# A change to a kernel

A Trainium2 kernel in raw Bass. Each change is traced through the code before it is run; then its result is given, and at the end why.

## The reference

~~~python
import numpy as np
import jax
import jax.numpy as jnp
def _softmax(x, axis=-1):
    return jax.nn.softmax(x, axis=axis)
def _gelu(x):
    return jax.nn.gelu(x, approximate=True)
def _silu(x):
    return jax.nn.silu(x)
def _sigmoid(x):
    return jax.nn.sigmoid(x)
def _layernorm(x, axis=-1, eps=1e-05):
    m = jnp.mean(x, axis=axis, keepdims=True)
    v = jnp.var(x, axis=axis, keepdims=True)
    return (x - m) / jnp.sqrt(v + eps)
def _scatter_add(tgt, idx, src, axis=0):
    return tgt.at[idx].add(src)
def _segment_sum(src, seg, n):
    return jax.ops.segment_sum(src, seg, n)
kernel_name = 'mk_seq_postln_d1_jaxref_r4_cf2db9'
def setup_inputs(seed: int=0):
    np.random.seed(seed)
    _w = jnp.asarray
    def _L0_attn_setup():
        import jax, jax.numpy as jnp
        import numpy as np
        B, L, D, H = (4, 256, 256, 16)
        HD = D // H
        MAX_LEN = 256
        SCALE = HD ** 0.5
        def _rel_idx(seq_len):
            r = jnp.arange(seq_len)
            dist = r[None, :] - r[:, None]
            return jnp.clip(dist, -MAX_LEN, MAX_LEN) + MAX_LEN
        key = jax.random.key(seed)
        ks = jax.random.split(key, 7)
        sd = 1.0 / np.sqrt(D)
        x = jax.random.normal(ks[0], (B, L, D), dtype=jnp.float32)
        Wq = jax.random.normal(ks[1], (D, D), dtype=jnp.float32) * sd
        Wk = jax.random.normal(ks[2], (D, D), dtype=jnp.float32) * sd
        Wv = jax.random.normal(ks[3], (D, D), dtype=jnp.float32) * sd
        Wo = jax.random.normal(ks[4], (D, D), dtype=jnp.float32) * sd
        pek = jax.random.normal(ks[5], (2 * MAX_LEN + 1, HD), dtype=jnp.float32) / np.sqrt(HD)
        pev = jax.random.normal(ks[6], (2 * MAX_LEN + 1, HD), dtype=jnp.float32) / np.sqrt(HD)
        return {'x': x, 'Wq': Wq, 'Wk': Wk, 'Wv': Wv, 'Wo': Wo, 'pek': pek, 'pev': pev}
    _L0_attn_in = _L0_attn_setup()
    def _L0_ffn_setup():
        import jax, jax.numpy as jnp
        import numpy as np
        DIM = 256
        HIDDEN = 768
        SCALE = 1.0 / 127.0
        def _dequant(w_int, dtype):
            return w_int.astype(dtype) * jnp.asarray(SCALE, dtype)
        key = jax.random.key(seed)
        k_x, k_g, k_u, k_d = jax.random.split(key, 4)
        x = jax.random.normal(k_x, (4, 512, DIM), dtype=jnp.float32)
        w_gate = jax.random.randint(k_g, (HIDDEN, DIM), -127, 128, dtype=jnp.int32)
        w_up = jax.random.randint(k_u, (HIDDEN, DIM), -127, 128, dtype=jnp.int32)
        w_down = jax.random.randint(k_d, (DIM, HIDDEN), -127, 128, dtype=jnp.int32)
        return {'x': x, 'w_gate': w_gate, 'w_up': w_up, 'w_down': w_down}
    _L0_ffn_in = _L0_ffn_setup()
    _d = {'L0_attn_x': _L0_attn_in['x'], 'L0_attn_Wq': _L0_attn_in['Wq'], 'L0_attn_Wk': _L0_attn_in['Wk'], 'L0_attn_Wv': _L0_attn_in['Wv'], 'L0_attn_Wo': _L0_attn_in['Wo'], 'L0_attn_pek': _L0_attn_in['pek'], 'L0_attn_pev': _L0_attn_in['pev'], 'L0_ffn_w_gate': _L0_ffn_in['w_gate'], 'L0_ffn_w_up': _L0_ffn_in['w_up'], 'L0_ffn_w_down': _L0_ffn_in['w_down']}
    _x0 = _d['L0_attn_x']
    _d['L0_attn_x'] = jax.random.normal(jax.random.fold_in(jax.random.key(seed), 1), (16, 1024, 256), dtype=_x0.dtype)
    del _x0
    return _d
def reference(L0_attn_x, L0_attn_Wq, L0_attn_Wk, L0_attn_Wv, L0_attn_Wo, L0_attn_pek, L0_attn_pev, L0_ffn_w_gate, L0_ffn_w_up, L0_ffn_w_down):
    def _L0_attn_ref(x, Wq, Wk, Wv, Wo, pek, pev):
        import jax, jax.numpy as jnp
        import numpy as np
        B, L, D, H = (4, 256, 256, 16)
        HD = D // H
        MAX_LEN = 256
        SCALE = HD ** 0.5
        def _rel_idx(seq_len):
            r = jnp.arange(seq_len)
            dist = r[None, :] - r[:, None]
            return jnp.clip(dist, -MAX_LEN, MAX_LEN) + MAX_LEN
        b, s, _ = x.shape
        def proj(W):
            return (x @ W.T).reshape(b, s, H, HD).transpose(0, 2, 1, 3)
        Q, K, V = (proj(Wq), proj(Wk), proj(Wv))
        scores = jnp.einsum('bhqd,bhkd->bhqk', Q, K) / SCALE
        idx = _rel_idx(s)
        rel_k = pek[idx]
        scores = scores + jnp.einsum('bhqd,qkd->bhqk', Q, rel_k) / SCALE
        causal = jnp.tril(jnp.ones((s, s), dtype=bool))
        scores = jnp.where(causal[None, None], scores, -jnp.inf)
        attn = jax.nn.softmax(scores, axis=-1)
        out = jnp.einsum('bhqk,bhkd->bhqd', attn, V)
        rel_v = pev[idx]
        out = out + jnp.einsum('bhqk,qkd->bhqd', attn, rel_v)
        out = out.transpose(0, 2, 1, 3).reshape(b, s, D)
        return out @ Wo.T
    def _L0_ffn_ref(x, w_gate, w_up, w_down):
        import jax, jax.numpy as jnp
        import numpy as np
        DIM = 256
        HIDDEN = 768
        SCALE = 1.0 / 127.0
        def _dequant(w_int, dtype):
            return w_int.astype(dtype) * jnp.asarray(SCALE, dtype)
        wg = _dequant(w_gate, x.dtype)
        wu = _dequant(w_up, x.dtype)
        wd = _dequant(w_down, x.dtype)
        gate = jnp.einsum('bsd,hd->bsh', x, wg)
        up = jnp.einsum('bsd,hd->bsh', x, wu)
        h = jax.nn.silu(gate) * up
        return jnp.einsum('bsh,dh->bsd', h, wd)
    x = L0_attn_x
    x = _layernorm(x + _L0_attn_ref(x, L0_attn_Wq, L0_attn_Wk, L0_attn_Wv, L0_attn_Wo, L0_attn_pek, L0_attn_pev), axis=-1)
    x = _layernorm(x + _L0_ffn_ref(x, L0_ffn_w_gate, L0_ffn_w_up, L0_ffn_w_down), axis=-1)
    return x
_drawn_inputs = setup_inputs
def setup_inputs(seed=0):
    import zlib
    import numpy as np
    out = dict(_drawn_inputs(seed))
    spreads = {}
    factors = {}
    for name, (base, spread) in spreads.items():
        noise = np.random.default_rng([zlib.crc32(name.encode()), seed]).standard_normal(out[name].shape)
        drawn = base * np.exp(spread * noise) if base else spread * noise
        out[name] = jnp.asarray(drawn.astype(out[name].dtype))
    for name, factor in factors.items():
        out[name] = (out[name] * factor).astype(out[name].dtype)
    return out
~~~

## The kernel

This version passes the check below. Parts that the changes do not touch are left out, as marked.

~~~python
from contextlib import ExitStack
import concourse.bass as bass
from concourse import mybir
ALU = mybir.AluOpType
ACT = mybir.ActivationFunctionType
F32 = mybir.dt.float32
BF16 = mybir.dt.bfloat16
I32 = mybir.dt.int32
AX = mybir.AxisListType
P = 128
HD = 16
MAXD = 256
GRP = 4
CHUNK = 512
CT = CHUNK // P
TERMS_Q = (0, 1, 2, 0, 1, 0)
TERMS_K = (2, 1, 0, 1, 0, 0)
RUNS = ((0, 3, 0), (3, 2, 0), (5, 1, 0)), ((0, 3, 0), (3, 2, 1), (5, 1, 2))
ROWS = HD * len(TERMS_Q)
NEG = -1.0e30
BIG = 3.0e38
EPS = 1e-5
W_SCALE = 1.0 / 127.0
BAND = MAXD + P
ROW = GRP * MAXD
WIDE = ROW + P
def peeled(eng, n, body):
    body(0, True, n == 1)
    if n > 2:
        with eng.Fori(1, n - 1) as i:
            body(i, False, False)
    if n > 1:
        body(n - 1, False, True)
def written_out(n, body):
    for r in range(n):
        body(r, r == 0, r == n - 1)
def project(nc, x, wq, wk, wv, pek, pev, qk_scr, v_scr):
# ... lines 38 to 40 left out
    with ExitStack() as ctx:
        sb = lambda n, s, d=F32: ctx.enter_context(nc.sbuf_tensor(n, s, d))
        ps = lambda n, s: ctx.enter_context(nc.psum_tensor(n, s, F32))
        sem = lambda n: ctx.enter_context(nc.semaphore(n))
# ... lines 45 to 69 left out
        def part(m, i):
            return parts[:, m, i if m < 2 else 2 - i]
        @block.sync
        def _(sp):
# ... lines 74 to 79 left out
            def load(r, j):
                sp.dma_start(x_in[:, j], x[r, j * CHUNK:(j + 1) * CHUNK, :]
                             .rearrange("(t p) d -> p t d", p=P)).then_inc(x_loaded[j], 16)
            load(0, 0)
            load(0, 1)
            def body(r, first, last):
                for j in range(2):
                    if not last:
                        sp.wait_ge(xt_mm, 2 * (2 * r + j) + 2)
                        load(r + 1, j)
                    for m in range(4):
                        sp.wait_ge(lo_ready, 4 * (2 * r + j) + m + 1)
                        for g in range(2):
                            sp.dma_start(qk_scr[m // 2, r * 2 + m % 2, g, :, :, j * CHUNK:(j + 1) * CHUNK]
                                         .rearrange("s p t -> p s t"), parts[g * P // 2:(g + 1) * P // 2, m]) \
                                .then_inc(part_saved[m], 16)
                    for h in range(2):
                        sp.wait_ge(v_ready, 2 * (2 * r + j) + h + 1)
                        for g in range(4):
                            sp.dma_start(
                                v_scr[r * 4 + g, j * CHUNK + h * 2 * P:j * CHUNK + (h + 1) * 2 * P, :]
                                .rearrange("(t p) c -> p t c", p=P),
                                v_out[:, h, :, g * GRP:(g + 1) * GRP, :].rearrange("p t h c -> p t (h c)")) \
                                .then_inc(v_saved[h], 16)
            peeled(sp, n_iter, body)
            for i in range(4):
                sp.wait_ge(part_saved[i], 16 * 4 * n_iter)
            for i in range(2):
                sp.wait_ge(v_saved[i], 16 * 8 * n_iter)
        @block.gpsimd
        def _(pool):
            pool.memset(ident[:, :], 0.0).then_inc(id_zero, 1)
            pool.wait_ge(id_zero, 1)
            pool.affine_select(out=ident[:, :], in_=ident[:, :], compare_op=ALU.not_equal, fill=1.0, base=0,
                               pattern=[[-1, P]], channel_multiplier=1).then_inc(id_ready, 1)
            pool.memset(v_out[:, :, :, :, :], 1.0).then_inc(v_pad, 1)
            def body(r, first, last):
                for j in range(2):
                    for m in range(4):
                        n = 4 * (2 * r + j) + m
                        pool.wait_ge(mid_ready, n + 1)
                        pool.tensor_tensor(part(m, 2), rest[:, m % 2], part(m, 1), ALU.subtract) \
                            .then_inc(lo_ready, 1)
            peeled(pool, n_iter, body)
        @block.tensor
        def _(pe):
            pe.wait_ge(id_ready, 1)
            pe.wait_ge(w_loaded, 16 * 6)
            for i in range(3):
                for c in range(2):
                    n = 2 * i + c
                    if n >= 2:
                        pe.wait_ge(w_ready, n - 1)
                    for t in range(2):
                        mm = pe.transpose(tr_ps[:, n % 2, t * P:(t + 1) * P], w_in[:, i, t, c * P:(c + 1) * P], ident[:, :])
                    mm.then_inc(w_tr, 1)
            pe.wait_ge(w_ready, 6)
            def transposes(r, j):
                pe.wait_ge(x_loaded[j], 16 * (r + 1))
                for c in range(2):
                    for t in range(CT):
                        mm = pe.transpose(tr_ps[:, c, t * P:(t + 1) * P], x_in[:, j, t, c * P:(c + 1) * P], ident[:, :])
                    mm.then_inc(xt_mm, 1)
            transposes(0, 0)
            def body(r, first, last):
                for j in range(2):
                    pe.wait_ge(xt_ready, 2 * (2 * r + j) + 2)
                    for m in range(4):
                        n = 4 * (2 * r + j) + m
                        if m >= 2 or j or not first:
                            pe.wait_ge(full_ready, n - 1)
                        for c in range(2):
                            mm = pe.matmul(pr_ps[:, m % 2], w_t[:, m // 2, c, (m % 2) * P:(m % 2 + 1) * P],
                                           x_t[:, j, c], start=(c == 0), stop=(c == 1))
                        mm.then_inc(pr_mm, 1)
                    if j == 0 or not last:
                        transposes(r + j, 1 - j)
                    for h in range(2):
                        if j or not first:
                            pe.wait_ge(v_ready, 2 * (2 * r + j) + h - 1)
                        for t in range(2):
                            for c in range(2):
                                mm = pe.matmul(v_ps[:, h, t], x_t[:, j, c, (2 * h + t) * P:(2 * h + t + 1) * P],
                                               w_t[:, 2, c], start=(t == 0 and c == 0), stop=(c == 1),
                                               skip_group_check=True)
                        mm.then_inc(v_mm, 1)
            peeled(pe, n_iter, body)
        @block.scalar
        def _(act):
            for n in range(6):
                act.wait_ge(w_tr, n + 1)
                dst, src = w_t[:, n // 2, n % 2], tr_ps[:, n % 2, 0:dim]
                if n < 4:
                    dst = dst.rearrange("p (g d h) -> p g h d", d=HD, h=GRP)
                    src = src.rearrange("p (g h d) -> p g h d", d=HD, h=GRP)
                act.activation(dst, src, ACT.Copy).then_inc(w_ready, 1)
            def take_x(r, j):
                for c in range(2):
                    act.wait_ge(xt_mm, 2 * (2 * r + j) + c + 1)
                    act.activation(x_t[:, j, c], tr_ps[:, c], ACT.Copy).then_inc(xt_ready, 1)
            take_x(0, 0)
            def body(r, first, last):
                for j in range(2):
                    def middle(m):
                        act.wait_ge(rest_ready, 4 * (2 * r + j) + m + 1)
                        if j or not first:
                            act.wait_ge(part_saved[m], 32 * (2 * r + j))
                        act.activation(part(m, 1), rest[:, m % 2], ACT.Copy).then_inc(mid_ready, 1)
                    for m in range(4):
                        n = 4 * (2 * r + j) + m
                        act.wait_ge(pr_mm, n + 1)
                        if m >= 2 or j or not first:
                            act.wait_ge(rest_ready, n - 1)
                        if m < 2:
                            act.activation(full[:, m % 2], pr_ps[:, m % 2], ACT.Copy, scale=float(HD) ** -0.5) \
                                .then_inc(full_ready, 1)
                        else:
                            act.activation(full[:, m % 2], pr_ps[:, m % 2], ACT.Identity, bias=pe0[:, 0:1]) \
                                .then_inc(full_ready, 1)
                        if m:
                            middle(m - 1)
                    if j == 0 or not last:
                        if j or not first:
                            act.wait_ge(v_mm, 2 * (2 * r + j))
                        take_x(r + j, 1 - j)
                    middle(3)
            peeled(act, n_iter, body)
        @block.vector
        def _(dve):
            dve.wait_ge(w_loaded, 16 * 6)
            dve.wait_ge(v_pad, 1)
            def body(r, first, last):
                for j in range(2):
                    for m in range(4):
                        n = 4 * (2 * r + j) + m
                        dve.wait_ge(full_ready, n + 1)
                        if j or not first:
                            dve.wait_ge(part_saved[m], 32 * (2 * r + j))
                        dve.tensor_copy(part(m, 0), full[:, m % 2]).then_inc(hi_ready, 1)
                        dve.wait_ge(hi_ready, n + 1)
                        if m >= 2 or j or not first:
                            dve.wait_ge(lo_ready, n - 1)
                        dve.tensor_tensor(rest[:, m % 2], full[:, m % 2], part(m, 0), ALU.subtract) \
                            .then_inc(rest_ready, 1)
                    for h in range(2):
                        dve.wait_ge(v_mm, 2 * (2 * r + j) + h + 1)
                        if j or not first:
                            dve.wait_ge(v_saved[h], 16 * 4 * (2 * r + j))
                        dve.tensor_tensor(
                            v_out[:, h, :, :, 0:HD].rearrange("p t h c -> p (t h) c"),
                            v_ps[:, h].rearrange("p t (h c) -> p (t h) c", c=HD),
                            pv0[:, :].unsqueeze(1).to_broadcast([P, 2 * dim // HD, HD]), ALU.add).then_inc(v_ready, 1)
            peeled(dve, n_iter, body)
def attention(nc, qk_scr, v_scr, pek, pev, attn):
    n_iter, groups, width, seq = attn.shape
    QB = seq // P
    TILES = 2 * QB
    RING = 3
    LEAD = 3
    DEPTH = 4
    SET = 5
    VW = 2 * HD
    assert QB == 8 and groups == 2 and width == GRP * VW and BAND == 3 * P
    B_OLD, B_RAW, B_OWN, B_STEP = 0, ROW - P, 2 * ROW, ROW
    BIAS_W = B_OWN + GRP * MAXD
    X_OLD, X_RAW, X_OWN, X_STEP = 0, WIDE, ROW + WIDE + BAND, WIDE + P
    PROB_W = X_OWN + GRP * MAXD
    with ExitStack() as ctx:
        sb = lambda n, s, d=F32: ctx.enter_context(nc.sbuf_tensor(n, s, d))
        ps = lambda n, s: ctx.enter_context(nc.psum_tensor(n, s, F32))
        sem = lambda n: ctx.enter_context(nc.semaphore(n))
        sem2 = lambda n: [sem(f"{n}{i}") for i in range(2)]
        bias_scr = nc.dram_tensor("bias_scr", (4, P + P * WIDE), F32).ap()
        prob_scr = nc.dram_tensor("prob_scr", (4, P * WIDE), F32).ap()
        ident = sb("a_ident", [P, P])
        pk_in = sb("a_pk_in", [HD, MAXD + 1])
        pk_diff = sb("a_pk_diff", [HD, MAXD])
        pk_rest = sb("a_pk_rest", [HD, MAXD])
        pk_parts = sb("a_pk_parts", [HD, 3, MAXD], BF16)
        pk = sb("a_pk", [P, MAXD], BF16)
        pv_in = sb("a_pv_in", [P, 2, HD])
        pv_0 = sb("a_pv_0", [P, HD])
        pv = sb("a_pv", [P, 2, VW])
        q_s = sb("a_q", [P, 2, GRP, seq], BF16)
        k_s = sb("a_k", [P, 2, GRP, seq], BF16)
        v_s = sb("a_v", [P, 2, QB, GRP, VW])
        b_out = sb("a_b_out", [P, 2, GRP, MAXD])
        bias = sb("a_bias", [P, 2, BIAS_W])
        neg_s = sb("a_neg_s", [P, 2, BAND])
        far_neg = sb("a_far_neg", [P, GRP])
        neg_max = sb("a_neg_max", [P, GRP])
        far = [sb(f"a_far{i}", [P, GRP, n * P]) for i, n in enumerate((QB - 3, 1))]
        prob = sb("a_prob", [P, 4, PROB_W])
        wide0 = sb("a_wide0", [P, P + GRP * P])
        older = sb("a_older", [P, GRP + 1, P])
        none = sb("a_none", [P, GRP + 1, P])
        p_t = [sb(f"a_p_t{i}", [P, GRP, n * P]) for i, n in enumerate((QB, QB // 2))]
        band = sb("a_band", [P, 2, GRP, MAXD])
        band_t = sb("a_band_t", [P, 2, GRP, MAXD])
        o_t = sb("a_o_t", [P, 2, P])
        s_ps = ps("a_s_ps", [P, 2, seq])
        t_ps = ps("a_t_ps", [P, RING, 512])
        o_ps = ps("a_o_ps", [P, 512])
        id_zero, id_ready, set_ready = sem("a_id_zero"), sem("a_id_ready"), sem("a_set_ready")
        pe_loaded, pk_step, pk_placed, pv_ready = sem("a_pe_loaded"), sem("a_pk_step"), sem("a_pk_placed"), sem("a_pv_ready")
        pad_saved = sem("a_pad_saved")
        pool_turn, dve_turn = sem("a_pool_turn"), sem("a_dve_turn")
        qk_loaded, v_loaded = sem2("a_qk_loaded"), sem2("a_v_loaded")
        b_mm, b_evac = sem("a_b_mm"), sem("a_b_evac")
        b_saved, b_loaded = sem2("a_b_saved"), sem2("a_b_loaded")
        qk_mm, far_max, max_ready, exp_ready = sem("a_qk_mm"), sem("a_far_max"), sem("a_max_ready"), sem("a_exp_ready")
        old_masked, own_masked = sem("a_old_masked"), sem("a_own_masked")
        older_ready, wide_ready = sem("a_older_ready"), sem("a_wide_ready")
        p_saved, p_loaded = [sem(f"a_p_saved{i}") for i in range(4)], sem2("a_p_loaded")
        t_mm, r_mm = sem("a_t_mm"), sem("a_r_mm")
        t_evac = {"act": sem("a_t_evac_act"), "dve": sem("a_t_evac_dve")}
        r_evac = sem2("a_r_evac")
        pv_mm, o_mm, o_evac = sem("a_pv_mm"), sem("a_o_mm"), sem("a_o_evac")
        stored = sem2("a_stored")
        block = ctx.enter_context(nc.Block())
        BIAS_SLOTS = (0, 2)
        BAND_SLOTS = ((3, 2), (0, 3))
        VALUE_SLOTS = ((2, 2), (3, 2), (0, 3))
        REL_SLOT = (1, 3)
        LOADS = ((0, 0),), ((1, 0),), ((0, 1), (0, 2)), ((1, 1), (1, 2))
        ORDER = (7, 3, 6, 2, 5, 1, 4, 0)
        def q_block(k):
            return ORDER[k % QB]
        def near(qb):
            return min(qb + 1, 3)
        def spread(first, step, n):
            return bass.AP(first.tensor, first.offset, [first.ap[0], [step, n], first.ap[-1]])
        def slots(tile, at, n):
            return spread(tile[:, at:at + P], MAXD, n)
        def near_bias(par, h, n):
            at = B_OLD + h * MAXD + (3 - n) * B_STEP
            return spread(bias[:, par, at:at + P], B_STEP, n)
        def near_prob(k, h, n):
            if q_block(k) == 0:
                return wide0[:, (h + 1) * P:(h + 2) * P].unsqueeze(1)
            at = X_OLD + h * MAXD + (3 - n) * X_STEP
            return spread(prob[:, k % 4, at:at + P], X_STEP, n)
        def prob_block(k, h, b):
            qb = q_block(k)
            if qb == 0:
                return wide0[:, (h + 1) * P:(h + 2) * P]
            if b <= qb - 3:
                return far[k % 2][:, h, b * P:(b + 1) * P]
            at = X_OLD + h * MAXD + (b - qb + 2) * X_STEP
            return prob[:, k % 4, at:at + P]
        def wide_prob(k):
            return prob[:, k % 4, X_RAW:X_RAW + WIDE] if q_block(k) else wide0[:, :]
        def run_of(qb):
            return ROW if qb else GRP * P
        def moved_bias(k):
            return b_out[:, k % 2].rearrange("p h j -> p (h j)")[:, 0:run_of(q_block(k))]
        def moved_band(k):
            return band[:, k % 2].rearrange("p h j -> p (h j)")[:, 0:run_of(q_block(k))]
        def band_block(k, h, n):
            if q_block(k) == 0:
                return moved_band(k)[:, h * P:(h + 1) * P]
            return band[:, k % 2, h, n * P:(n + 1) * P]
        def first_j(qb):
            return P if qb == 0 else 0
        def upto(per_tile, r, k):
            whole = sum(per_tile(q_block(t)) for t in range(TILES))
            return r * whole + (k // TILES) * whole + sum(per_tile(q_block(t)) for t in range(k % TILES))
        def t_banks(qb):
            return [range(b, min(b + 4, qb + 1)) for b in range(0, qb + 1, 4)]
        def t_engine(qb, u, i):
            return ("dve", "act")[i if qb >= 4 else u % 2]
        def band_engine(i):
            return ("dve", "act")[i]
        def t_done(eng, r, k, u, i):
            banks = lambda qb: [(h, b) for h in range(GRP) for b in range(len(t_banks(qb))) if t_engine(qb, h, b) == eng]
            of_tile = banks(q_block(k))
            return upto(lambda qb: len(banks(qb)), r, k) + (len(of_tile) if i < 0 else of_tile.index((u, i)) + 1)
        def t_made(r, k, u):
            return upto(lambda qb: GRP * len(t_banks(qb)), r, k) + (u + 1) * len(t_banks(q_block(k)))
        def pair(r, k):
            return 16 * (QB * r + k // 2 + 1)
        def quad(r, k):
            return 16 * (QB // 2 * r + k // 4 + 1)
        def valid(kk, first, last):
            return (kk >= 0 or not first) and (kk < TILES or not last)
        def plan(k, first, last):
            jobs = []
            ok = lambda kk: valid(kk, first, last)
            for u in range(GRP):
                if ok(k + LEAD) and u in BIAS_SLOTS:
                    jobs.append(("bias", u, k + LEAD, BIAS_SLOTS.index(u)))
                if ok(k - 1):
                    jobs += [("p", u, k - 1, i) for i in range(len(t_banks(q_block(k - 1))))]
                for i, (at, back) in enumerate(BAND_SLOTS):
                    if u == at and ok(k - back):
                        jobs.append(("band", u, k - back, i))
            return jobs
        def bank_user_before(k, pos, first, last):
            users = plan(k, first, last)[pos % RING:pos:RING]
            back = 0
            while not users and back < 4:
                back += 1
                users = plan(k - back, first, last)[pos % RING::RING]
            return users[-1] if users else None
        def wait_evac(eng, r, job):
            kind, u, kk, i = job
            if kind == "band":
                eng.wait_ge(r_evac[i], TILES * r + kk + 1)
            elif kind == "p":
                who = t_engine(q_block(kk), u, i)
                eng.wait_ge(t_evac[who], t_done(who, r, kk, u, i))
            else:
                eng.wait_ge(b_evac, 2 * (TILES * r + kk) + i + 1)
        def steps(first, last):
            return range(-LEAD if first else 0, TILES + (DEPTH - 1 if last else 0))
        def ahead(k, u, last):
            k, u = k + (u + 1) // GRP, (u + 1) % GRP
            return (k, u) if k >= 0 and (k < TILES or not last) else None
        def read_out(eng, copy, name, r, k, u, first, last):
            for pos, (kind, uu, kk, i) in enumerate(plan(k, first, last)):
                if uu != u:
                    continue
                par, bank, j = kk % 2, t_ps[:, pos % RING], first_j(q_block(kk))
                by_head = bank.rearrange("p (h j) -> p h j", h=2)[:, :, j:]
                if kind == "p" and t_engine(q_block(kk), u, i) == name:
                    blocks = t_banks(q_block(kk))[i]
                    eng.wait_ge(t_mm, t_made(r, kk, u) - len(t_banks(q_block(kk))) + i + 1)
                    if valid(kk - 2, first, last):
                        eng.wait_ge(pv_mm, TILES * r + kk - 1)
                    copy(p_t[par][:, u, blocks[0] * P:(blocks[-1] + 1) * P], bank[:, 0:len(blocks) * P]) \
                        .then_inc(t_evac[name], 1)
                if kind == "band" and band_engine(i) == name:
                    eng.wait_ge(r_mm, 2 * (TILES * r + kk) + i + 1)
                    if valid(kk - 2, first, last):
                        eng.wait_ge(o_mm, TILES * r + kk - 1)
                    copy(band_t[:, par, 2 * i:2 * i + 2, j:], by_head).then_inc(r_evac[i], 1)
                if kind == "bias" and name == "act":
                    eng.wait_ge(b_mm, 2 * (TILES * r + kk) + i + 1)
                    if i == 0 and valid(kk - 2, first, last):
                        eng.wait_ge(b_saved[par], pair(r, kk - 2))
                    half = run_of(q_block(kk)) // 2
                    dst = moved_bias(kk)[:, i * half:(i + 1) * half].rearrange("p (h j) -> p h j", h=2)
                    copy(dst, by_head).then_inc(b_evac, 1)
        @block.sync
        def _(sp):
            sp.dma_start(pk_in[:, :], pek[0:MAXD + 1, :].rearrange("j d -> d j"),
                         allow_slow_non_contiguous=True).then_inc(pe_loaded, 16)
            sp.dma_start(pv_in[:, :, :], pev[1:MAXD + 1, :].rearrange("(b p) d -> p b d", p=P)).then_inc(pe_loaded, 16)
            sp.dma_start(pv_0[:, :], pev[0:1, :].to_broadcast([P, HD])).then_inc(pe_loaded, 16)
            def load_qk(r, g, some=((0, 0), (1, 0), (0, 1), (0, 2), (1, 1), (1, 2))):
                for which, n in some:
                    first, count, at = RUNS[which][n]
                    rows = qk_scr[which, r, g].rearrange("s (d h) t -> (s d) (h t)", h=GRP)
                    dst = (q_s, k_s)[which][first * HD:(first + count) * HD, g].rearrange("p h t -> p (h t)")
                    sp.dma_start(dst, rows[at * HD:(at + count) * HD, :]).then_inc(qk_loaded[g], 16)
            def load_v(r, g):
                sp.dma_start(v_s[:, g].rearrange("p b h c -> p b (h c)"),
                             v_scr[2 * r + g].rearrange("(b p) c -> p b c", p=P)).then_inc(v_loaded[g], 16)
            load_qk(0, 0)
            load_v(0, 0)
            sp.wait_ge(pk_step, 5)
            for i, part in enumerate(TERMS_K):
                sp.dma_start(pk[i * HD:(i + 1) * HD, :], pk_parts[:, part]).then_inc(pk_placed, 16)
            sp.wait_ge(set_ready, SET)
            for slot in range(4):
                sp.dma_start(bias_scr[slot:slot + 1, 0:P], wide0[0:1, 0:P]).then_inc(pad_saved, 16)
                pads = bias_scr[slot, P:P + P * WIDE].rearrange("(q c) -> q c", c=WIDE)[:, ROW:WIDE]
                sp.dma_start(pads, wide0[:, 0:P]).then_inc(pad_saved, 16)
            sp.wait_ge(pad_saved, 16 * 8)
            def body(r, first, last):
                r_prev, r_next = r - 1, r + 1
                for k in steps(first, last):
                    ok = lambda kk: valid(kk, first, last)
                    T = TILES * r + k
                    if k >= 0 and ok(k - 2):
                        par = k % 2
                        if ok(k - 4):
                            sp.wait_ge(r_mm, 2 * (T - 4) + 2)
                        sp.wait_ge(set_ready, SET)
                        sp.wait_ge(p_saved[(k - 2) % 4], quad(r, k - 2))
                        n = run_of(q_block(k - 2))
                        src = bass.AP(prob_scr.tensor, (k - 2) % 4 * P * WIDE + 1, [[n + P + 1, P], [1, n]])
                        sp.dma_start(moved_band(k - 2), src).then_inc(p_loaded[par], 16)
                    if k >= 0 and ok(k - 1):
                        sp.wait_ge(wide_ready, T)
                        n = run_of(q_block(k - 1)) + P
                        rows = prob_scr[(k - 1) % 4, 0:P * n].rearrange("(q c) -> q c", c=n)
                        sp.dma_start(rows, wide_prob(k - 1)).then_inc(p_saved[(k - 1) % 4], 16)
                    if ok(k + LEAD):
                        par = (k + LEAD) % 2
                        sp.wait_ge(b_evac, 2 * TILES * r + 2 * (k + LEAD) + 2)
                        n = run_of(q_block(k + LEAD))
                        rows = bias_scr[(k + LEAD) % 4, P:P + P * (n + P)].rearrange("(q c) -> q c", c=n + P)
                        sp.dma_start(rows[:, 0:n], moved_bias(k + LEAD)).then_inc(b_saved[par], 16)
                    if k + 2 >= 0 and ok(k + 2):
                        par, slot = k % 2, (k + 2) % 4
                        if ok(k):
                            sp.wait_ge(max_ready, 4 * T + 4)
                            sp.wait_ge(set_ready, SET)
                        sp.wait_ge(b_saved[par], pair(r, k + 2))
                        qb = q_block(k + 2)
                        n, at = (WIDE, P - 1) if qb else (GRP * P, 2 * P - 1)
                        src = bass.AP(bias_scr.tensor, slot * (P + P * WIDE) + at, [[run_of(qb) + P - 1, P], [1, n]])
                        sp.dma_start(bias[:, par, B_RAW:B_RAW + n], src).then_inc(b_loaded[par], 16)
                    g_next = k // QB + 1
                    if 0 <= k < TILES and (g_next == 1 or not last):
                        if k % QB == 0:
                            if ok(k - 1):
                                sp.wait_ge(qk_mm, 4 * TILES * r + 4 * k)
                        if k % QB < len(LOADS):
                            load_qk(r_next if g_next == 2 else r, g_next % 2, LOADS[k % QB])
                        if k % QB == 4:
                            if ok(k - 5):
                                sp.wait_ge(o_mm, T - 4)
                            load_v(r_next if g_next == 2 else r, g_next % 2)
                    if k >= 0 and ok(k - 3):
                        par = (k - 3) % 2
                        qb, g = q_block(k - 3), ((k - 3) % TILES) // QB
                        if not ok(k + LEAD):
                            sp.wait_ge(o_evac, T - 2)
                        row = attn[r_prev if k < 3 else r]
                        sp.dma_start(row[g, :, qb * P:(qb + 1) * P], o_t[:, par]).then_inc(stored[par], 16)
            written_out(n_iter, body)
            for par in range(2):
                sp.wait_ge(stored[par], 16 * QB * n_iter)
                sp.wait_ge(b_saved[par], 16 * QB * n_iter)
            for slot in range(4):
                sp.wait_ge(p_saved[slot], 16 * QB // 2 * n_iter)
        @block.gpsimd
        def _(pool):
            fills = ((pv[:, :, HD:VW], 0.0), (prob[:, :, :], 0.0), (wide0[:, :], 0.0), (older[:, :, :], 0.0),
                     (none[:, :, :], 0.0))
            for n, (tile, number) in enumerate(fills):
                if n:
                    pool.wait_ge(set_ready, n)
                pool.memset(tile, number).then_inc(set_ready, 1)
            pool.wait_ge(set_ready, SET)
            pool.memset(ident[:, :], 0.0).then_inc(id_zero, 1)
            pool.wait_ge(id_zero, 1)
            pool.affine_select(out=ident[:, :], in_=ident[:, :], compare_op=ALU.not_equal, fill=1.0, base=0,
                               pattern=[[-1, P]], channel_multiplier=1).then_inc(id_ready, 1)
            per_head = [[0, GRP], [1, P]]
            zero, neg = pool.to_reg(0.0), pool.to_reg(NEG)
            def widen(r, k, first, last):
                qb, T, p = q_block(k), TILES * r + k, prob[:, k % 4]
                pool.wait_ge(exp_ready, 4 * T + 4)
                if valid(k - 1, first, last):
                    pool.wait_ge(wide_ready, T)
                if qb == 0:
                    pool.sem_inc(wide_ready, 1)
                    return
                pool.sem_inc(pool_turn, 1)
                if qb >= 2:
                    pool.affine_select(out=older[:, 0:GRP], in_=slots(p, X_OLD, GRP), compare_op=ALU.is_gt,
                                       fill=zero, base=0, pattern=per_head, channel_multiplier=-1).then_inc(older_ready, 1)
                    pool.wait_ge(older_ready, upto(lambda b: int(b >= 2), r, k) + 1)
                pool.tensor_tensor(slots(p, X_RAW, GRP + 1), (older if qb >= 2 else none)[:, :, :],
                                   slots(p, X_OWN - MAXD, GRP + 1), ALU.add).then_inc(wide_ready, 1)
            def mask(r, k):
                par, qb = k % 2, q_block(k)
                pool.wait_ge(b_loaded[par], pair(r, k))
                pool.sem_inc(pool_turn, 1)
                if qb >= 2:
                    pool.affine_select(out=slots(bias[:, par], B_OLD, GRP), in_=slots(bias[:, par], B_RAW, GRP),
                                       compare_op=ALU.is_gt, fill=zero, base=0, pattern=per_head, channel_multiplier=-1) \
                        .then_inc(old_masked, 1)
                raw = slots(bias[:, par], B_RAW + MAXD, GRP) if qb else spread(bias[:, par, B_RAW:B_RAW + P], P, GRP)
                pool.affine_select(out=slots(bias[:, par], B_OWN, GRP), in_=raw,
                                   compare_op=ALU.is_ge, fill=neg, base=0, pattern=[[0, GRP], [-1, P]],
                                   channel_multiplier=1).then_inc(own_masked, 1)
            def body(r, first, last):
                for k in steps(first, last):
                    if k >= 0 and valid(k - 1, first, last):
                        widen(r, k - 1, first, last)
                    if k + 1 >= 0 and valid(k + 1, first, last):
                        mask(r, k + 1)
            written_out(n_iter, body)
        @block.tensor
        def _(pe):
            pe.wait_ge(id_ready, 1)
            pe.wait_ge(pk_placed, 16 * len(TERMS_K))
            pe.wait_ge(pv_ready, 1)
            def scores(r, k, u, first, last):
                g, qb = (k // QB) % 2, q_block(k)
                unit = 4 * (TILES * r + k) + u
                if not (first and 4 * k + u < 2):
                    pe.wait_ge(exp_ready, unit - 1)
                for c in range(0, (qb + 1) * P, 512):
                    e = min(c + 512, (qb + 1) * P)
                    mm = pe.matmul(s_ps[:, u % 2, c:e], q_s[0:ROWS, g, u, qb * P:(qb + 1) * P],
                                   k_s[0:ROWS, g, u, c:e], start=True, stop=True)
                mm.then_inc(qk_mm, 1)
            def biases(r, k, c, bank):
                g, qb = (k // QB) % 2, q_block(k)
                if k % QB == 0 and c == 0:
                    pe.wait_ge(qk_loaded[g], 16 * 6 * (r + k // TILES + 1))
                j = first_j(qb)
                for h in range(2):
                    mm = pe.matmul(bank[:, h * MAXD + j:(h + 1) * MAXD],
                                   q_s[0:ROWS, g, 2 * c + h, qb * P:(qb + 1) * P], pk[0:ROWS, j:],
                                   start=(h == 0), stop=True, skip_group_check=True)
                mm.then_inc(b_mm, 1)
            def values(r, k, part, first, last):
                g, qb, par = (k // QB) % 2, q_block(k), k % 2
                n = len(VALUE_SLOTS)
                if part == 0:
                    for name in ("act", "dve"):
                        pe.wait_ge(t_evac[name], t_done(name, r, k, 0, -1))
                    if k % QB == 0:
                        pe.wait_ge(v_loaded[g], 16 * (r + k // TILES + 1))
                    if valid(k - 1, first, last):
                        pe.wait_ge(o_evac, TILES * r + k)
                for j in range((qb + 1) * part // n, (qb + 1) * (part + 1) // n):
                    for h in range(GRP):
                        mm = pe.matmul(o_ps[h * VW:(h + 1) * VW, 0:P], v_s[:, g, j, h],
                                       p_t[par][:, h, j * P:(j + 1) * P], start=(j == 0), stop=False)
                if part == n - 1:
                    mm.then_inc(pv_mm, 1)
            def relative(r, k):
                par = k % 2
                for i in range(2):
                    pe.wait_ge(r_evac[i], TILES * r + k + 1)
                for n in range(first_j(q_block(k)) // P, 2):
                    for h in range(GRP):
                        mm = pe.matmul(o_ps[h * VW:(h + 1) * VW, 0:P], pv[:, n], band_t[:, par, h, n * P:(n + 1) * P],
                                       start=False, stop=(n == 1))
                mm.then_inc(o_mm, 1)
            def body(r, first, last):
                for k in steps(first, last):
                    ok = lambda kk: valid(kk, first, last)
                    jobs = plan(k, first, last)
                    for u in range(GRP):
                        if ahead(k, u, last):
                            scores(r, *ahead(k, u, last), first, last)
                        at, back = VALUE_SLOTS[-1]
                        if u == at and ok(k - back) and k >= 0:
                            values(r, k - back, len(VALUE_SLOTS) - 1, first, last)
                        for pos, job in enumerate(jobs):
                            kind, uu, kk, i = job
                            if uu != u:
                                continue
                            bank = t_ps[:, pos % RING]
                            before = bank_user_before(k, pos, first, last)
                            if before:
                                wait_evac(pe, r, before)
                            if kind == "bias":
                                biases(r, kk, i, bank)
                            elif kind == "p":
                                pe.wait_ge(exp_ready, 4 * (TILES * r + kk) + u + 1)
                                for n, b in enumerate(t_banks(q_block(kk))[i]):
                                    mm = pe.transpose(bank[:, n * P:(n + 1) * P],
                                                      prob_block(kk, u, b), ident[:, :])
                                mm.then_inc(t_mm, 1)
                            else:
                                pe.wait_ge(p_loaded[kk % 2], pair(r, kk))
                                for n in range(4):
                                    if (n % 2) * P >= first_j(q_block(kk)):
                                        mm = pe.transpose(bank[:, n * P:(n + 1) * P],
                                                          band_block(kk, 2 * i + n // 2, n % 2),
                                                          ident[:, :])
                                mm.then_inc(r_mm, 1)
                        if (u, 3) == REL_SLOT and ok(k - 3) and k >= 0:
                            relative(r, k - 3)
                        for part, (at, back) in enumerate(VALUE_SLOTS[:-1]):
                            if u == at and ok(k - back) and k >= 0:
                                values(r, k - back, part, first, last)
            written_out(n_iter, body)
        @block.scalar
        def _(act):
            act.wait_ge(set_ready, SET)
            def body(r, first, last):
                for k in steps(first, last):
                    ok = lambda kk: valid(kk, first, last)
                    T = TILES * r + k
                    for u in range(GRP):
                        if 0 <= k < TILES:
                            par, qb = k % 2, q_block(k)
                            lo = max(0, qb - 2) * P
                            w = (qb + 1) * P - lo
                            if ok(k - 2):
                                act.wait_ge(t_mm, t_made(r, k - 2, u))
                            if u == 0 and ok(k - 4):
                                act.wait_ge(p_saved[k % 4], quad(r, k - 4))
                            act.wait_ge(max_ready, 4 * T + u + 1)
                            e = act.activation(near_prob(k, u, near(qb)),
                                               neg_s[:, u % 2, 0:w].rearrange("p (b c) -> p b c", c=P), ACT.Exp,
                                               bias=neg_max[:, u:u + 1], scale=-1.0)
                            if lo:
                                e = act.activation(far[par][:, u, 0:lo], s_ps[:, u % 2, 0:lo], ACT.Exp,
                                                   bias=neg_max[:, u:u + 1])
                            e.then_inc(exp_ready, 1)
                        read_out(act, lambda o, i: act.activation(o, i, ACT.Copy), "act", r, k, u, first, last)
                        if u == 1 and ok(k - 3) and k >= 0:
                            act.wait_ge(o_mm, T - 2)
                            if ok(k - 5):
                                act.wait_ge(stored[(k - 3) % 2], pair(r, k - 5))
                            act.activation(o_t[:, (k - 3) % 2], o_ps[:, 0:P], ACT.Copy).then_inc(o_evac, 1)
            written_out(n_iter, body)
        @block.vector
        def _(dve):
# ... lines 680 to 712 left out
            def body(r, first, last):
                for k in steps(first, last):
                    ok = lambda kk: valid(kk, first, last)
                    T = TILES * r + k
                    for u in range(GRP):
                        if ahead(k, u, last):
                            maximum(r, *ahead(k, u, last))
                        read_out(dve, dve.tensor_copy, "dve", r, k, u, first, last)
            written_out(n_iter, body)
def feed_forward(nc, x, attn, wo, wg, wu, wd, out):
    nb, seq, dim = x.shape
    hid = wg.shape[0]
    HC = hid // P
# ... lines 726 to 728 left out
    with ExitStack() as ctx:
        sb = lambda n, s, d=F32: ctx.enter_context(nc.sbuf_tensor(n, s, d))
        ps = lambda n, s: ctx.enter_context(nc.psum_tensor(n, s, F32))
        sem = lambda n: ctx.enter_context(nc.semaphore(n))
# ... lines 733 to 775 left out
        LN_STEPS = 10
        def weight_jobs():
            for c in range(2):
                yield wo_t[:, c], [wo_in[:, t, c * P:(c + 1) * P] for t in range(2)]
            for i in range(2):
                for c in range(2):
                    for s in (0, 3):
                        yield (w_t[:, i, c, s * P:(s + 3) * P],
                               [w_int[:, i, t, c * P:(c + 1) * P].bitcast(F32) for t in range(s, s + 3)])
            for h in range(HC):
                yield wd_t[:, h], [wd_int[:, t, h * P:(h + 1) * P].bitcast(F32) for t in range(2)]
# ... lines 787 to 792 left out
            def load(r, j):
                sp.dma_start(x_in[:, j], x_d[r, j]).then_inc(in_loaded[j], 16)
                for k in range(2):
                    for w in range(2):
                        sp.dma_start(a_in[:, j, k, w], a_d[2 * r + k, w, :, :, j * CHUNK:(j + 1) * CHUNK]) \
                            .then_inc(in_loaded[j], 16)
            load(0, 0)
            load(0, 1)
            def body(r, first, last):
                for j in range(2):
                    c = 2 * r + j
                    if not last:
                        sp.wait_ge(y_taken, 2 * c + 2)
                        load(r + 1, j)
                    sp.wait_ge(normed[1], 4 * c + 4)
                    sp.dma_start(o_d[r, j], o_out[:, j]).then_inc(stored[j], 16)
# ... lines 809 to 843 left out
            def body(r, first, last):
                for j in range(2):
                    if j == 0 or not last:
                        moments(2 * r + j + 1, 0)
                    moments(2 * r + j, 1)
# ... lines 849 to 861 left out
            def attn_output(c):
                pe.wait_ge(at_ready, 2 * c + 2)
                for b in range(2):
                    for t in range(2):
                        for k in range(2):
                            mm = pe.matmul(y_ps[:, b, t], a_t[:, k, (2 * b + t) * P:(2 * b + t + 1) * P], wo_t[:, k],
                                           start=(t == 0 and k == 0), stop=(k == 1), skip_group_check=True)
                    mm.then_inc(y_mm, 1)
            def z_transposes(j, c):
                for t in range(CT):
                    pe.wait_ge(normed[0], 4 * c + t + 1)
                    for k in range(2):
                        mm = pe.transpose(tr_ps[:, k, t * P:(t + 1) * P], z[:, j, t, k * P:(k + 1) * P], ident[:, :])
                        if t == CT - 1:
                            mm.then_inc(zt_mm, 1)
            attn_output(0)
            z_transposes(0, 0)
            def body(r, first, last):
                for j in range(2):
                    c = 2 * r + j
                    more = j == 0 or not last
                    def hidden(m):
                        n = HC * c + m
                        if m >= 2 or j or not first:
                            pe.wait_ge(h_ready, n - 1)
                        for ps_, i in ((g_ps, 0), (u_ps, 1)):
                            for k in range(2):
                                mm = pe.matmul(ps_[:, m % 2], w_t[:, i, k, m * P:(m + 1) * P], z_t[:, k],
                                               start=(k == 0), stop=(k == 1))
                        mm.then_inc(g_mm, 1)
                    pe.wait_ge(zt_ready, 2 * c + 2)
                    for m in range(3):
                        hidden(m)
                    hidden(3)
                    if more:
                        if j or not first:
                            pe.wait_ge(d_taken, 2 * c)
                        attn_output(c + 1)
                    hidden(4)
                    hidden(5)
                    if more:
                        pe.wait_ge(y_taken, 2 * c + 4)
                    for m in range(HC):
                        if more and m == HC - 1:
                            z_transposes(1 - j, c + 1)
                        for b in range(2):
                            for t in range(2):
                                if b == 0 and t == 0:
                                    pe.wait_ge(h_ready, HC * c + m + 1)
                                mm = pe.matmul(y_ps[:, b, t], h_t[:, m, (2 * b + t) * P:(2 * b + t + 1) * P],
                                               wd_t[:, m], start=(m == 0 and t == 0), stop=(m == HC - 1),
                                               skip_group_check=True)
                            if m == HC - 1:
                                mm.then_inc(d_mm, 1)
# ... lines 916 to 921 left out
            def take(mm, ready, dst, c):
                for k in range(2):
                    act.wait_ge(mm, 2 * c + k + 1)
                    act.activation(dst[:, k], tr_ps[:, k], ACT.Copy).then_inc(ready, 1)
            take(zt_mm, zt_ready, z_t, 0)
            def body(r, first, last):
                for j in range(2):
                    c = 2 * r + j
                    for m in range(HC):
                        n = HC * c + m
                        act.wait_ge(g_mm, n + 1)
                        if m >= 2 or j or not first:
                            act.wait_ge(h_ready, n - 1)
                        act.activation(gate[:, m % 2], g_ps[:, m % 2], ACT.Silu).then_inc(g_ready, 1)
                    if j == 0 or not last:
                        take(zt_mm, zt_ready, z_t, c + 1)
            peeled(act, nb, body)
        @block.vector
        def _(dve):
# ... lines 941 to 944 left out
            def residual(mm, taken, dst, other, c):
                for b in range(2):
                    dve.wait_ge(mm, 2 * c + b + 1)
                    dve.tensor_tensor(dst[:, 2 * b:2 * b + 2], other[:, 2 * b:2 * b + 2], y_ps[:, b], ALU.add) \
                        .then_inc(taken, 1)
# ... lines 950 to 959 left out
            def invert(j, loads, k):
                if k == 0:
                    dve.wait_ge(in_loaded[j], 16 * 5 * loads)
                for c in range(0, CHUNK, CHUNK // 2):
                    dve.reciprocal(inverse[:, k, c:c + CHUNK // 2], a_in[:, j, k, 1, c:c + CHUNK // 2]).then_inc(inv_ready, 1)
            def normalise(chunk, j):
                for k in range(2):
                    dve.wait_ge(inv_ready, 4 * chunk + 2 * k + 2)
                    dve.tensor_tensor(a_t[:, k], a_in[:, j, k, 0], inverse[:, k], ALU.mult).then_inc(at_ready, 1)
# ... lines 969 to 975 left out
            def body(r, first, last):
                for j in range(2):
                    c = 2 * r + j
                    more = j == 0 or not last
                    for m in range(HC):
                        n = HC * c + m
                        if m == 1 and more:
                            invert(1 - j, r + j + 1, 1)
                        if m == 2 and more:
                            normalise(c + 1, 1 - j)
                        if m == HC - 1 and more:
                            residual(y_mm, y_taken, x1, x_in[:, 1 - j], c + 1)
                        dve.wait_ge(g_ready, n + 1)
                        dve.tensor_tensor(h_t[:, m], gate[:, m % 2], u_ps[:, m % 2], ALU.mult).then_inc(h_ready, 1)
                    if more:
                        norm(0, c + 1, x1, y_taken, z[:, 1 - j])
                    residual(d_mm, d_taken, x2, z[:, j], c)
                    if not first:
                        dve.wait_ge(stored[j], 16 * r)
                    norm(1, c, x2, d_taken, o_out[:, j], None if last else (lambda: invert(j, r + 2, 0)))
            peeled(dve, nb, body)
def build(nc, x, wq, wk, wv, wo, pek, pev, wg, wu, wd, out):
    nb, seq, dim = x.shape
    qk_scr = nc.dram_tensor("qk_scr", (2, nb * 2, 2, 3, P // 2, seq), BF16).ap()
    v_scr = nc.dram_tensor("v_scr", (nb * 4, seq, GRP * 2 * HD), F32).ap()
    attn = nc.dram_tensor("attn_scr", (nb * 2, 2, P, seq), F32).ap()
    project(nc, x, wq, wk, wv, pek, pev, qk_scr, v_scr)
    attention(nc, qk_scr, v_scr, pek, pev, attn)
    feed_forward(nc, x, attn, wo, wg, wu, wd, out)
_INS = ["L0_attn_x", "L0_attn_Wq", "L0_attn_Wk", "L0_attn_Wv", "L0_attn_Wo", "L0_attn_pek", "L0_attn_pev",
        "L0_ffn_w_gate", "L0_ffn_w_up", "L0_ffn_w_down"]
def kernel(**inputs):
# ... lines 1008 to 1013 left out
    for name in _INS:
        a = _np.ascontiguousarray(inputs[name])
        arrays[f"in_{name}"] = a
        args.append(nc.dram_tensor(f"in_{name}", a.shape, _mybir.dt.from_np(a.dtype), kind="ExternalInput").ap())
    out = nc.dram_tensor("out_0", inputs["L0_attn_x"].shape, _mybir.dt.float32, kind="ExternalOutput").ap()
# ... lines 1019 to 1022 left out
~~~

## The check

Each version is built for the chip and then run in the instruction-level simulator with its race detector on. The run must end, and the outputs must be finite and agree with the reference within bounds. A version can fail by a data race, a semaphore race, a deadlock, NaN or inf, wrong values, a read of memory that it has not written, or a refusal by the build. The simulator fills memory that was never written with NaN and refuses most reads of bytes that still belong to an earlier tile. The race detector takes semaphore waits and drains, with what follows from them, as order. Queue order serves between TensorE's matmuls and transposes, except in the row-tile case below; on another engine it does not order a compute instruction's write after an earlier compute instruction's read, whatever the distance. It also counts as data races, when nothing orders them, two engines on one PSUM bank and 32-partition quadrant, reads included; two matmuls from different row tiles of one tiling mode into one bank and quadrant; and two Pool instructions in which different Q7 cores both read or both write the same 16 partitions, the cores being counted from each operand's start partition. A wait on an engine's compute instruction covers its earlier compute instructions. Most reads of SBUF or PSUM bytes last written under another tensor's name are refused, padding included.

## Change 1, to the kernel above

~~~diff
--- before.py
+++ after.py
@@ -302,7 +302,7 @@
         VALUE_SLOTS = ((2, 2), (3, 2), (0, 3))
         REL_SLOT = (1, 3)
         LOADS = ((0, 0),), ((1, 0),), ((0, 1), (0, 2)), ((1, 1), (1, 2))
-        ORDER = (7, 3, 6, 2, 5, 1, 4, 0)
+        ORDER = (7, 0, 6, 1, 5, 2, 4, 3)
         def q_block(k):
             return ORDER[k % QB]
         def near(qb):
~~~

### Trace

1. The diff has one hunk. `ORDER` goes from (7,3,6,2,5,1,4,0) to (7,0,6,1,5,2,4,3). `q_block(k)` changes for k%8 in {1,3,5,7}. Touched by index: the `bias_scr` and `prob_scr` slots (k%4), the `prob` slots, `wide0`, `far`, `p_t`, `b_out`, `band`, and every count made by `upto`. No shape or semaphore is altered.

2. Do the parity-sized buffers still fit? Even k gives 7,6,5,4 and odd k gives 0,1,2,3. `far[0]` has 5 blocks and needs qb-2 = 5 at most. `far[1]` has 1 block and needs 1 for qb=3. `p_t` has 8 and 4 blocks and needs 8 and 4. These fit.

3. Do the counts follow? `upto` sums over `q_block(t)`, and `t_done`, `t_made` and the `older_ready` wait all use it. Example: at k=5 (qb=2), earlier tiles with qb>=2 are k=0,2,4, so Pool waits for 4; its own `older` select is the fourth increment. `b_mm`, `r_mm`, `exp_ready` and `wide_ready` count per tile. The waits in `maximum` are left out and are not judged.

4. Is `prob_scr` safe for the compact tile at k=1? The writer stores `wide_prob(1)` = `wide0[:, :]`, 640 columns by 128 rows, contiguous. The reader starts at 1 with partition step 641 and count 512, so row q covers columns q+1 to q+512, at most 639. Every byte is written: `wide0` is memset and `near_prob` fills columns 128 to 639. This closes.

5. Is `prob` slot 1 sound for k=5 (qb=2) after k=1 used `wide0`? The memset `(prob[:, :, :], 0.0)` covers it, and Exp fills the three near blocks. `widen` reads the own slots from X_OWN-256 = 2304; that first block is the memset zero. `wide0` is rewritten at k=9, after `act.wait_ge(p_saved[k % 4], quad(r, k - 4))`, whose k=5 save follows the k=1 save on that slot, and after `t_mm` past tile 1. This closes.

6. `bias_scr` has two layouts. Start-up writes columns 0 to 127 of each slot, then `pads`: relative to P, columns 1024 to 1151 of rows of pitch 1152. A tile with qb != 0 fills columns 0 to 1023 of that pitch, so the slot becomes complete. A tile with qb = 0 has n = 512 and pitch 640; `rows[:, 0:n]` writes only columns 0 to 511 of each 640, leaving 512 to 639 alone.

7. What does the load for qb = 0 read? `n, at` = (512, 255), partition step 512+127 = 639. Relative to P, row q begins at 127+639q = 640q + (127-q). Row 0 covers 127 to 638 and row 1 covers 640+126 to 640+637. So row 0 reads relative 512 to 638, which is the gap.

8. Who wrote those bytes first? Under the old order qb=0 was k=7, slot 3. Tile k=3 (qb=2) had already used slot 3, writing 0 to 1023 of each 1152, and the pads covered the rest, so the gap held old finite data. Under the new order qb=0 is k=1, slot 1, stored at step -2 as the first tile of that slot. The pad writes there reach relative 1024 to 1151 for row 0, not 512 to 639. Step -3 stores tile 0 to slot 0. Step -1 loads tile 1 after `b_saved[1]` reaches 16. Nothing has written relative 512 to 638 of slot 1.

9. Does the mask rescue it? `mask` for qb=0 keeps column j of head h only where q >= j, giving source column 127-q+128h+j <= 511. The gap values are all replaced by `neg`, so scores would stay arithmetically right. But the DMA and then `affine_select` over `bias[:, par, B_RAW...]` both read the unwritten NaN bytes. The mask acts after the read and does not close it.

10. Do overwritten pads harm k=5 (qb=2, slot 1)? The load reads columns c-1-q; pad positions fall only at j <= q of the old block, replaced by zero, or at j > q of the last own block, replaced by NEG. The middle blocks start at column 127-q, never in a pad. Finite stale data there is harmless, and tile 5's full store completes the slot.

11. Weighing: the arithmetic, capacities and printed waits survive the new order. The fault comes in the prologue, on every schedule: at step -1 the load of tile 1 reads `bias_scr` slot 1 bytes that neither pads nor tile wrote. It should be met as a read of never-written memory; reporting it as NaN on the way is the near alternative, and a pass would need the simulator to tolerate masked unwritten bytes.

Verdict before the run: it reads memory that it has not written, or goes out of bounds (chance of passing: 10 in 100).

### Result

The version produced NaN or inf.

~~~text
NonfiniteError: bias_scr has 7281 nan elements, 11.10992431640625%
~~~

## Trying a fix

Steps 6 to 8 found it: tile 1's load of `bias_scr` covers 65536 elements, and 8128 lie in the unwritten gap. Pads cover 847 (rows 8, 17 to 125), leaving exactly 7281 NaN. Zeroing whole slots at start-up supplies the bytes for either pitch.

~~~diff
--- before.py
+++ after.py
@@ -444,6 +444,6 @@
             for slot in range(4):
                 sp.dma_start(bias_scr[slot:slot + 1, 0:P], wide0[0:1, 0:P]).then_inc(pad_saved, 16)
-                pads = bias_scr[slot, P:P + P * WIDE].rearrange("(q c) -> q c", c=WIDE)[:, ROW:WIDE]
-                sp.dma_start(pads, wide0[:, 0:P]).then_inc(pad_saved, 16)
+                whole = bias_scr[slot, P:P + P * WIDE].rearrange("(q c) -> q c", c=WIDE)
+                sp.dma_start(whole, prob[:, 3, 0:WIDE]).then_inc(pad_saved, 16)
             sp.wait_ge(pad_saved, 16 * 8)
             def body(r, first, last):
~~~

Each slot's 128 rows of 1152 columns become finite before any tile store. `prob` is zeroed before `set_ready` reaches SET, and the eight increments of `pad_saved` stay. New orderings are zero fill before tile stores, held by that wait, and the read of `prob` slot 3 before tile 3's Exp, likely held through load, mask and maximum. No memory is added. The left-out Vector lines remain the main risk, since their turn counts may assume the old order. Chance of passing: 87 in 100.

The patched version passed the check.

The run confirms that the zeroed slots remove the NaN, and that the left-out Vector lines hold under the new order in this check; the patched version was not run on a chip. The patch cures the unwritten read and keeps the whole change. It writes more than needed: slots 0, 2 and 3 are first stored by tiles 0, 2 and 3 at the full pitch, so their old pads would do.

## Why change 1 failed

The deciding rule is the check's: memory that was never written is NaN, and a load reads it even where a later mask drops the value. Before the change, block 0 was tile 7, and tile 3 had already filled slot 3 at the full pitch.

On a chip likely only the checker objects: gap bytes lie only where q < j, and `affine_select` with `fill=neg` replaces them; the printed `near_bias` starts past the raw copy. `maximum` is left out, and no chip run shows this (not run).

The trace in hindsight. The cause was reached. Steps 7 and 8 decided it. The message words it as NaN in `bias_scr`, which step 11 kept as the near alternative to a never-written read.

Step 9 held that masking does not excuse the read, and the run bears that out. The patched version keeps the new order, so the conclusions of steps 2 to 5 and 10 hold under this check. Step 3 left `maximum` open because its lines are left out; the patched version passed with them unchanged.

To carry over. When tiles that share scratch slots with different row pitches are reordered, follow each slot from its first user on and check that every skewed load reads only bytes that the start-up pads, its own store or an earlier tile's store wrote. A later mask does not excuse the read in this check.
